# A change to a kernel

A Trainium2 kernel in raw Bass. Each change is traced through the code before it is run; then its result is given, and at the end why.

## The inputs

From the reference program:

~~~python
kernel_name = 'mk_audio_tower_d1_tok_audfeat256_r4_9af0e5'
~~~

The reference program's inputs, by name, type and shape:

~~~text
x: float32 [128, 125, 64]
L0_tok_w: float32 [5, 1, 64]
L0_tok_b: float32 [64]
L0_tok_gamma: float32 [64]
L0_tok_beta: float32 [64]
L0_tok_alpha: float32 [64]
L0_attn_A_log: float32 [16]
L0_attn_D_param: float32 [64]
L0_attn_scale: float32 [64]
L0_attn_W_dt: float32 [64, 64]
L0_attn_b_dt: float32 [64]
L0_attn_W_B: float32 [16, 64]
L0_attn_b_B: float32 [16]
L0_attn_W_C: float32 [16, 64]
L0_attn_b_C: float32 [16]
L0_ffn_Wr: float32 [64, 64]
L0_ffn_br: float32 [64]
L0_ffn_W1: float32 [64, 64, 128]
L0_ffn_b1: float32 [64, 128]
L0_ffn_W2: float32 [64, 128, 64]
L0_ffn_b2: float32 [64, 64]
~~~

## The kernel

This version passes the check below. Parts that the changes do not touch are left out, as marked.

~~~python
from contextlib import ExitStack
import concourse.bass as bass
from concourse import mybir
F32 = mybir.dt.float32
I32 = mybir.dt.int32
U32 = mybir.dt.uint32
ALU = mybir.AluOpType
ACT = mybir.ActivationFunctionType
ET = mybir.EngineType
AX_X = mybir.AxisListType.X
P = 128
T_IN = 125
C = 64
TAPS = 5
L = 63
GL = 7
NG = L // GL
CHUNKS = 3
GPC = NG // CHUNKS
CL = GL * GPC
SL = 16
NSL = -(-L // SL)
PL = 8
NPL = -(-L // PL)
PUT = 3
PN = 2
N = 16
S = L + 1
DC = 16
NDC = C // DC
U = DC * S
BANK = 512
E = 64
HID = 128
TOK = P * L
ROW = 68
TILES = L + E - 1
PAIRS = TILES // 2
# ... lines 39 to 45 stand in the diff
DT_RESTART = 1e18
NPROJ = C + 2 * N
H_CR, HCP_CR, ADD_CR, G_CR, H2_CR = 4, 2, 2, 1, 1
RING = 4
WRING = 7
YRING = 4
WROW = HID + C + 1
OUT = 3 * C
CQ = -(-L // 8)
IDS = 32
def slab(n):
# ... lines 57 to 62 stand in the diff
    return k + 1 - dve_upto(k)
class Chain:
    def __init__(self, eng, sem, at=0):
        self.eng, self.sem, self.at = eng, sem, at
    def link(self, ins):
        ins.then_inc(self.sem, 1)
        self.at = self.at + 1
        self.eng.wait_ge(self.sem, self.at)
def build(nc, x, w, b, gamma, beta, alpha, A_log, D_param, scale, W_dt, b_dt, W_B, b_B, W_C, b_C,
          Wr, br, W1, b1, W2, b2, out):
# ... lines 73 to 75 left out
    with ExitStack() as ctx:
        def sb(name, shape, dt=F32):
            return ctx.enter_context(nc.sbuf_tensor(name, shape, dt))
        def sem(name):
            return ctx.enter_context(nc.semaphore(name))
        XPAIRS = L + 2
        x_w1 = sb("x_w1", [P, XPAIRS * P])
        hg = sb("hg", [P, L, C])
        xp1 = sb("xp1", [P, L, ROW])
        dt_t = sb("dt_t", [P, C * S])
        xt = sb("xt", [P, XPAIRS * P])
        us_lg = sb("us_lg", [P, C * S])
        bc = sb("bc", [P, 2 * N, S])
        w_ring = sb("w_ring", [P, 4, U])
        hh_ring = sb("hh_ring", [P, 5, U])
        ident = sb("ident", [P, P])
        ident2 = sb("ident2", [P, C])
        ones = sb("ones", [P, P])
        tri = sb("tri", [P, P])
        wconv = sb("wconv", [P, 3, C])
        wcol = sb("wcol", [P, 3])
# ... lines 97 to 103 stand in the diff
        eps = sb("eps", [P, 3])
        stats = sb("stats", [P, NG, 6])
        gn = sb("gn", [P, 5])
        pad_rows = sb("pad_rows", [P, 2 * UNIT * C])
        mx = sb("mx", [P, L, 8])
        mi = sb("mi", [P, L, 8], U32)
# ... lines 110 to 116 stand in the diff
        lsm = sb("lsm", [P, 7, L])
        gate2 = sb("gate2", [P, L])
        row_i = sb("row_i", [P, 4, L], I32)
        slot_i = sb("slot_i", [P, 2, L], I32)
        tile_no_i = sb("tile_no_i", [P, 1], I32)
        tile_no = sb("tile_no", [P, 1])
# ... lines 123 to 125 left out
        uT = xt[0:C + 1, 0:3 * GL * P].rearrange("p (k n) -> p k n", k=3)
        dt = dt_t[:, :]
        up = xt[:, C * S:2 * C * S]
        us3 = us_lg[:, :].rearrange("p (d s) -> p d s", s=S)
        logits = us_lg[:, 0:L * E].rearrange("p (l e) -> p l e", e=E)
        hh_flat = hh_ring[:, :, :].rearrange("p k n -> p (k n)")
        gtmp = hh_flat[:, 0:2 * SL * C].rearrange("p (k l d) -> p k l d", k=2, d=C)
        h_gamma = xt[:, 0:L * C].rearrange("p (l d) -> p l d", d=C)
# ... lines 134 to 146 stand in the diff
        w_in = x_w1[:, 0:o].rearrange("p (k t n) -> p k t n", k=WRING, n=WROW)
        rows_in = x_w1[:, o:o + RING * UNIT * P].rearrange("p (k q n) -> p k q n", k=RING, n=P)
        o += RING * UNIT * P
        xT_e = x_w1[:, o:o + 2 * P].rearrange("p (k n) -> p k n", k=2)
        o += 2 * P
        hT_e = x_w1[:, o:o + 4 * P].rearrange("p (k t n) -> p k t n", k=2, n=P)
        o += 4 * P
        y_e = x_w1[:, o:o + YRING * 2 * C].rearrange("p (k t d) -> p k t d", k=YRING, d=C)
        y1 = xt[:, 0:L * C].rearrange("p (l d) -> p l d", d=C)
        y2 = xt[:, L * C:2 * L * C].rearrange("p (l d) -> p l d", d=C)
        ps = ctx.enter_context(nc.psum_tensor("ps", [P, 8, BANK], F32))
        def banks(a, n):
            return ps[:, a:a + n, :].rearrange("p k n -> p (k n)")
        s_x = [sem(f"s_x{g}") for g in range(NG)]
# ... lines 161 to 165 left out
        s_moew = sem("s_moew")
        s_pack = sem("s_pack")
        s_padw = sem("s_padw")
        s_zero = sem("s_zero")
# ... lines 170 to 179 left out
        s_dve = sem("s_dve")
# ... lines 181 to 194 left out
        s_uTc = sem("s_uTc")
# ... lines 196 to 210 left out
        s_h = sem("s_h")
        s_hcv = sem("s_hcv")
        s_hcp = sem("s_hcp")
        s_skip = sem("s_skip")
        s_add = sem("s_add")
# ... lines 216 to 221 stand in the diff
        s_stat = sem("s_stat")
        s_std = sem("s_std")
        s_nmr = sem("s_nmr")
        s_ln2 = sem("s_ln2")
        s_cnt = sem("s_cnt")
        s_tot = sem("s_tot")
# ... lines 228 to 231 left out
        s_slot = sem("s_slot")
        s_disp = [sem(f"s_disp{k}") for k in range(2)]
# ... lines 234 to 243 left out
        s_yl = [[sem(f"s_yl{k}_{g}") for g in range(NG)] for k in range(2)]
# ... lines 245 to 256 left out
        def settle(eng):
            eng.sem_inc(s_settled, 1)
# ... lines 259 to 264 left out
        def _(sp):
            flat = x.rearrange("b t c -> b (t c)")
            cut = [0] + [min((2 * GL * (g + 1) + 2), T_IN) for g in range(NG - 1)] + [T_IN]
            sp.dma_start(wcol[0:C, 0:1], w[4, 0, :].rearrange("(c a) -> c a", a=1)).then_inc(s_wcol, 16)
            for g in range(NG):
                a, z = cut[g] * C, cut[g + 1] * C
                sp.dma_start(x_w1[:, P + a:P + z], flat[:, a:z]).then_inc(s_x[g], 16)
            for v in range(2):
                half = slice(v * C, (v + 1) * C)
                sp.dma_start(wst[0:C, half], W_dt).then_inc(s_wproj, 16)
                sp.dma_start(wst[C:C + N, half], W_B).then_inc(s_wproj, 16)
                sp.dma_start(wst[C + N:NPROJ, half], W_C).then_inc(s_wproj, 16)
            for g in range(NG):
                sp.wait_ge(s_x[g], 16)
                sp.sem_inc(s_xready, 1)
            sp.wait_ge(s_pool, 5)
            for k in range(2):
                sp.dma_start(sorted_rows[k].rearrange("(p j t) r -> p j (t r)", p=P, t=2 * UNIT),
                             pad_rows[:, :].unsqueeze(1).broadcast_to([P, UNITS, 2 * UNIT * C])
                             ).then_inc(s_padw, 16)
            for k in range(2):
# ... lines 286 to 293 stand in the diff
            sp.dma_start(packed[:, :, HID + C:WROW], b1.unsqueeze(2), allow_slow_non_contiguous=True).then_inc(s_pack, 16)
            sp.wait_ge(s_zero, 7)
            for t in range(2):
                sp.dma_start(b2w[t * C:(t + 1) * C, t * C:(t + 1) * C], b2).then_inc(s_b2, 16)
            def load_weights(h, q, es):
                n = h * PAIRS + q
                if n >= WRING:
                    sp.wait_ge(s_yb, n - WRING + 1)
                for t in range(2):
                    sp.dma_start(w_in[:, n % WRING, t, :], packed[bass.ds(es[t], 1), :, :].rearrange("a p n -> (a p) n")
                                 ).then_inc(s_win[n % WRING], 16)
            def load_rows(h, u):
                n = h * UNITS + u
                if n >= RING:
                    g, v = (n - RING) // UNITS, (n - RING) % UNITS
                    sp.wait_ge(s_rT, g * PAIRS + min(UNIT * (v + 1), PAIRS))
# ... lines 310 to 312 left out
            sp.wait_ge(s_pack, 16 * 4)
            sp.wait_ge(s_xT, NG)
            u = 0
            for n in range(2 * PAIRS):
                h, q = n // PAIRS, n % PAIRS
                ahead = min(n - WRING + 2 + 2 * UNIT, 2 * PAIRS - 1)
                while n >= WRING and u <= unit_of(ahead) and (u < UNITS or n >= PAIRS):
                    if u % UNITS == 0:
                        sp.wait_ge(s_disp[u // UNITS], 16 * L)
                    load_rows(u // UNITS, u % UNITS)
                    u = u + 1
                if q == 0:
                    sp.wait_ge(s_tei, h + 1)
# ... lines 326 to 329 left out
            for g in range(NG):
                sp.wait_ge(s_fin, g + 1)
                sp.dma_start(out[:, g * GL:(g + 1) * GL, :], hg[:, g * GL:(g + 1) * GL, :]
                             ).then_inc(s_out, 16)
            sp.wait_ge(s_out, 16 * NG)
        @block.gpsimd
        def _(pool):
# ... lines 337 to 353 left out
            for g in range(NG):
                span = slice(GL * g, GL * (g + 1))
# ... lines 356 to 363 left out
            def normalise(g):
                m = slice(eight(g).stop - PN, eight(g).stop)
                scale, shift = (lsm[:, i, m].unsqueeze(2).broadcast_to([P, PN, C]) for i in (5, 6))
                pool.wait_ge(s_nm, PL * g // SL + 1)
                ch.link(pool.tensor_tensor(xn[:, m, :], hg[:, m, :], scale, ALU.mult))
                pool.tensor_tensor(xn[:, m, :], xn[:, m, :], shift, ALU.add).then_inc(s_lnq, 1)
            def scaled(n):
                m = slab(n)
                pool.wait_ge(s_ln, min(2 * n + 2, NPL))
                pool.wait_ge(s_lnq, min(2 * n + 2, NPL))
# ... lines 374 to 387 left out
            def make_w(c, k):
                if k == 0:
                    pool.wait_ge(s_up, c + 1)
                pool.wait_ge(s_h, c * N + k + 1)
                settle(pool)
                pool.tensor_tensor(w_ring[:, k % 4, :].rearrange("p (d s) -> p d s", s=S),
                                   up3[:, bass.ds(c * DC, DC), :],
                                   bc[:, k:k + 1, :].broadcast_to([P, DC, S]), ALU.mult).then_inc(s_w, 1)
            def chunk(c, last):
                for k in range(N):
# ... lines 398 to 401 left out
                    if not (last and k == N - 1):
                        pool.wait_ge(s_h, c * N + k + 1 + H_CR)
                        pool.wait_ge(s_add, c * (N + 1) + k + ADD_CR)
                        pool.tensor_tensor(hc_buf(k), h_buf(k),
                                           bc[:, N + k:N + k + 1, :].broadcast_to([P, DC, S]),
                                           ALU.mult).then_inc(s_hcp, 1)
            pool.wait_ge(s_bdiv, 1)
            make_w(0, 0)
            pool.wait_ge(s_up, 2)
            make_w(0, 1)
            pool.wait_ge(s_up, NDC)
# ... lines 413 to 429 stand in the diff
                for l in range(L):
                    pool.indirect_dma_start(
                        out=y[:, l, :], out_offset=None, in_=expert_out[k],
                        in_offset=bass.IndirectOffsetOnAxis(ap=slot_i[:, k, l:l + 1], axis=0)
                    ).then_inc(s_yl[k][l // GL], 16)
        @block.tensor
        def _(pe):
            def x_transposes(g, k):
                pe.wait_ge(s_xready, g + 1)
                t = banks(2 * k, 2)
                for j in range(GL):
                    last = pe.transpose(t[:, j * P:(j + 1) * P],
                                        x_w1[:, (GL * g + 1 + j) * P:(GL * g + 2 + j) * P], ident[:, :])
                last.then_inc(s_xT, 1)
            def conv(g, k):
                o = ps[:, 6 + [0, 1, 0][k], :]
                for j in range(GL + 2):
                    lo, hi = max(j - 2, 0), min(j, GL - 1)
                    m = lo - (j - 2)
                    last = pe.matmul(o[:, lo * C:(hi + 1) * C], xt[:, (GL * g + j) * P:(GL * g + j + 1) * P],
                                     wconv[:, m:m + hi - lo + 1, :],
                                     start=(j == 0), stop=(j == GL + 1), skip_group_check=True)
                last.then_inc(s_conv, 1)
            pe.wait_ge(s_ident, 1)
            pe.wait_ge(s_zero, 4)
# ... lines 455 to 457 left out
            for g in range(NG):
# ... lines 459 to 463 left out
                pe.wait_ge(s_xTc, min(g + 2, NG))
# ... lines 465 to 468 left out
            pe.transpose(ps[:, 0, 0:NPROJ], wst[:, :], ident[0:NPROJ, 0:NPROJ]).then_inc(s_wT, 1)
            pe.wait_ge(s_wcat, 2)
            pe.wait_ge(s_zero, 6)
            pe.wait_ge(s_y, NG)
            def project(g):
                pe.wait_ge(s_uTc, g + 1)
                if g >= 2:
                    pe.wait_ge(s_projc, g - 1)
                for j in range(PL // 2):
                    a = NPROJ * 2 * (j % 2)
                    last = pe.matmul(ps[:, 4 + 2 * (g % 2) + j // 2, a:a + 2 * NPROJ], uP[:, g % PUT, j * P:(j + 1) * P],
                                     wcat[:, :], start=True, stop=True)
                last.then_inc(s_proj, 1)
            for g in range(NPL):
                pe.wait_ge(s_ln, g + 1)
                pe.wait_ge(s_lnq, g + 1)
                if g >= 2:
                    pe.wait_ge(s_uTc, g - 1)
                for j in range(PL // 2):
                    a = (PL * g + 2 * j) * C
                    last = pe.transpose(ps[:, g % 2, j * P:(j + 1) * P], xn_flat[:, a:a + P], ident[:, :])
                last.then_inc(s_uT, 1)
# ... lines 491 to 493 left out
            pe.wait_ge(s_up, NDC)
            def ssm_sums(c, last):
                pe.wait_ge(s_h2, c + H2_CR)
                half = DC // 2
                for k in range(-1, N):
                    if k < 0:
                        pe.wait_ge(s_skip, DC * (c + 1))
                    elif last and k == N - 1:
                        pe.wait_ge(s_hcv, 1)
                    else:
                        pe.wait_ge(s_hcp, c * N + k + 1 + HCP_CR)
                    buf = 4 if k < 0 else 2 + k % 2
                    for i in range(2):
                        ins = pe.matmul(ps[:, i, :], ident[:, :], hh_ring[:, buf, i * BANK:(i + 1) * BANK],
                                        start=(k < 0), stop=(k == N - 1), skip_group_check=True)
                    ins.then_inc(s_add, 1)
                    if k < 0:
                        for i in range(2):
                            pe.matmul(ps[:, i, :].rearrange("p (d s) -> p d s", s=S)[:, :, 1:S], ident[:, :],
                                      hg[:, :, bass.ds(c * DC + i * half, half)].rearrange("p l d -> p d l"),
                                      start=False, stop=False, skip_group_check=True)
# ... lines 515 to 547 stand in the diff
            def rows_T(n):
                u = unit_of(n)
                if n % PAIRS % UNIT == 0:
                    pe.wait_ge(s_rows[u % RING], 16 * (u // RING + 1))
                pe.transpose(ps[:, n % 2, 0:P], rows_in[:, u % RING, n % PAIRS % UNIT, :], ident[:, :]).then_inc(s_rT, 1)
            def hidden(n):
                pe.wait_ge(s_win[n % WRING], 32 * (n // WRING + 1))
                pe.wait_ge(s_rTc, n + 1)
                for t in range(2):
                    last = pe.matmul(ps[:, 2 + 2 * (n % 2) + t, 0:P], w_in[t * C:(t + 1) * C, n % WRING, t, 0:HID],
                                     xT_e[t * C:(t + 1) * C, n % 2, :], start=True, stop=True)
                last.then_inc(s_hid, 1)
            def outputs(n):
# ... lines 561 to 564 left out
                for t in range(2):
                    last = pe.matmul(ps[:, 6 + n % 2, t * OUT:(t + 1) * OUT], hT_e[:, n % 2, t, :],
                                     w_in[:, n % WRING, t, 0:OUT], start=True, stop=True)
                last.then_inc(s_yps, 1)
# ... lines 569 to 579 left out
            def bias_of(q):
# ... lines 581 to 583 left out
                for j in range(4):
                    last = pe.matmul(ps[:, 4 + q % 2, j * P:(j + 1) * P], cT[:, q % 2, j * P:(j + 1) * P], b2w[:, :],
                                     start=True, stop=True)
                last.then_inc(s_cb, 1)
            for q in range(CQ):
# ... lines 589 to 591 left out
                for j in range(4):
                    last = pe.transpose(ps[:, q % 2, j * P:(j + 1) * P],
                                        comb[0][:, 8 * q + 2 * j:8 * q + 2 * j + 2, :].rearrange("p l e -> p (l e)"), ident[:, :])
                last.then_inc(s_cT, 1)
# ... lines 596 to 599 left out
        def _(act):
# ... lines 601 to 630 left out
            def normalise(g):
                act.wait_ge(s_nm, PL * g // SL + 1)
                for l in range(PL * g, eight(g).stop - PN):
                    last = act.activation(xn[:, l, :], hg[:, l, :], ACT.Identity, scale=lsm[:, 5, l:l + 1],
# ... lines 635 to 664 left out
            for h in range(2):
# ... lines 666 to 669 left out
                for c in (2 * h, 2 * h + 1):
                    act.activation(r0[c], parts[c][0], ACT.Exp, scale=-1.0).then_inc(s_r0, 1)
            act.wait_ge(s_acols, 4)
            def sum_out(c):
                act.wait_ge(s_add, (c + 1) * (N + 1) + ADD_CR)
                settle(act)
                act.activation(hg[:, :, bass.ds(c * DC, DC)].rearrange("p l d -> p d l"),
                               banks(0, 2).rearrange("p (d s) -> p d s", s=S)[:, :, 1:S], ACT.Copy
                               ).then_inc(s_h2, 1)
# ... lines 679 to 685 left out
            def exps(c, behind):
                for k in range(N):
                    d = dt[:, bass.ds(c * U, U)]
                    act.wait_ge(s_g, c * N + k + G_CR)
# ... lines 690 to 692 left out
                    act.activation(banks(6, 2), d, ACT.Tanh, scale=a_exp[:, 2, k:k + 1]).then_inc(s_th, 1)
                    act.wait_ge(s_h, c * N + k - 1 + H_CR)
# ... lines 695 to 697 left out
                    act.activation(banks(2 + 2 * (k % 2), 2), d, ACT.Exp, scale=a_exp[:, 1, k:k + 1]
                                   ).then_inc(s_dA, 1)
                    if k == 2 and behind:
                        sum_out(c - 1)
                    if k == 4 and c + 1 < NDC:
                        act.wait_ge(s_add, c * (N + 1) + 1 + ADD_CR)
                    if 4 <= k < 4 + DC // 2 and c + 1 < NDC:
                        skip(c + 1, 2 * (k - 4))
# ... lines 706 to 746 stand in the diff
                act.wait_ge(s_rT, n + 1)
                act.activation(xT_e[:, n % 2, :], ps[:, n % 2, 0:P], ACT.Copy).then_inc(s_rTc, 1)
            def relu_A(n):
                act.wait_ge(s_hid, n + 1)
                if n >= 2:
                    act.wait_ge(s_yps, n - 1)
                act.activation(hT_e[:, n % 2, 0, :], ps[:, 2 + 2 * (n % 2), 0:P], ACT.Relu,
# ... lines 754 to 771 left out
            for q in range(CQ):
# ... lines 773 to 775 left out
                act.activation(cT[:, q % 2, :], ps[:, q % 2, :], ACT.Copy).then_inc(s_cTc, 1)
        @block.vector
        def _(dve):
            ch = Chain(dve, s_dve)
            dve.memset(x_w1[:, 0:P], 0.0).then_inc(s_zero, 1)
            dve.memset(xt[:, 0:P], 0.0).then_inc(s_zero, 1)
# ... lines 782 to 788 stand in the diff
                dve.sem_inc(s, n)
            dve.memset(wcol[C:P, 0:1], 0.0).then_inc(s_dve, 1)
            dve.memset(eps[:, 0:1], EPS_GN).then_inc(s_dve, 1)
            dve.memset(eps[:, 1:2], EPS_LN).then_inc(s_dve, 1)
            dve.memset(eps[:, 2:3], 1.0).then_inc(s_dve, 1)
            dve.memset(dt.rearrange("p (d s) -> p d s", s=S)[:, :, 0:1], DT_RESTART).then_inc(s_dve, 1)
            dve.memset(bc[:, :, 0:1], 0.0).then_inc(s_dve, 1)
            ch.at = 6
            ch.link(dve.memset(xn[:, L, :], 0.0))
# ... lines 798 to 804 left out
            with dve.Fori(0, CHUNKS) as c:
                for k in range(GPC):
# ... lines 807 to 809 left out
                    dve.tensor_tensor(y, ps[:, 6 + [0, 1, 0][k], 0:GL * C].rearrange("p (l d) -> p l d", d=C),
                                      vecs[:, 0:1, :].broadcast_to([P, GL, C]), ALU.add).then_inc(s_y, 1)
                    dve.wait_ge(s_y, g + 1)
                    dve.bn_stats(stats[:, bass.ds(g, 1), :].rearrange("p a s -> p (a s)"),
                                 y.rearrange("p l d -> p (l d)")).then_inc(s_dve, 1)
            ch.at = 8 + NG
            dve.wait_ge(s_dve, ch.at)
# ... lines 817 to 821 left out
            dve.tensor_scalar(ps[:, 2, C:2 * C], vecs[:, 3, :], -1.0, None, ALU.add).then_inc(s_dve, 1)
# ... lines 823 to 826 left out
            dve.wait_ge(s_hgamma, NG)
            def group_norm(n):
# ... lines 829 to 834 left out
                dve.scalar_tensor_tensor(out=t, in0=h, scalar=0.0, in1=alpha_1.broadcast_to([P, w, C]),
                                         op0=ALU.min, op1=ALU.mult).then_inc(s_neg, 1)
# ... lines 837 to 851 left out
            def factors(n):
# ... lines 853 to 855 left out
                dve.scalar_tensor_tensor(out=lsm[:, 6, m], in0=mean2[:, m], scalar=-0.5, in1=lsm[:, 5, m],
                                         op0=ALU.mult, op1=ALU.mult).then_inc(s_nm, 1)
            def projected(g):
# ... lines 859 to 861 left out
                for i, (k0, k1, w) in enumerate(cuts):
                    a = 1 + PL * g + 4 * k0
                    span = slice(a, a + (k1 - k0) * w)
                    bias = b_proj[:, :].unsqueeze(2).unsqueeze(3).broadcast_to([P, NPROJ, k1 - k0, w])
                    dve.tensor_tensor(dt3[:, :, span].rearrange("p n (k m) -> p n k m", m=w), t[:, 0:C, k0:k1, 0:w],
                                      bias[:, 0:C], ALU.add).then_inc(s_dve, 1)
                    ch.at = ch.at + 1
                    last = dve.tensor_tensor(bc[:, :, span].rearrange("p n (k m) -> p n k m", m=w), t[:, C:NPROJ, k0:k1, 0:w],
                                             bias[:, C:NPROJ], ALU.add)
                    if i + 1 < len(cuts):
                        last.then_inc(s_dve, 1)
                        ch.at = ch.at + 1
                last.then_inc(s_projc, 1)
            def magnitudes(n):
                m = slab(n)
                dve.wait_ge(s_dve, ch.at)
# ... lines 878 to 894 left out
            dve.wait_ge(s_projc, NPL)
            dve.wait_ge(s_acols, 1)
            dve.tensor_scalar(a_exp[:, 1, :], a_exp[:, 0, :], -1.0, None, ALU.mult).then_inc(s_acols, 1)
            dve.tensor_scalar(a_exp[:, 2, :], a_exp[:, 0, :], -0.5, None, ALU.mult).then_inc(s_acols, 1)
            dve.reciprocal(a_exp[:, 3, :], a_exp[:, 0, :]).then_inc(s_acols, 1)
            dve.wait_ge(s_acols, 4)
# ... lines 901 to 907 stand in the diff
                ch.link(dve.scalar_tensor_tensor(out=d, in0=d, scalar=0.0, in1=t, op0=ALU.max, op1=ALU.add))
                dve.tensor_scalar(d, d, DT_MIN, None, ALU.max).then_inc(s_dt, 1)
            dve.wait_ge(s_dt, NDC)
            for c, (t, d, v, u) in enumerate(parts):
                r = banks(6 - 2 * c, 2)
                dve.wait_ge(s_r0, c + 1)
                ch.link(dve.tensor_tensor(t, d, r, ALU.mult))
                ch.link(dve.scalar_tensor_tensor(out=r, in0=t, scalar=-2.0, in1=r, op0=ALU.add, op1=ALU.mult))
                dve.tensor_tensor(v, r, u, ALU.mult).then_inc(s_up, 1)
            def times_tanh(i, k):
# ... lines 918 to 920 left out
                dve.tensor_tensor(wv, banks(6, 2), wv, ALU.mult).then_inc(s_g, 1)
            def times_c(c, k):
                dve.wait_ge(s_h, c * N + k + 1 + H_CR)
                dve.wait_ge(s_add, c * (N + 1) + k + ADD_CR)
                dve.tensor_tensor(hc_buf(k), h_buf(k), bc[:, N + k:N + k + 1, :].broadcast_to([P, DC, S]),
                                  ALU.mult).then_inc(s_hcv, 1)
            def ssm_chunk(c, last):
                for k in range(N):
# ... lines 929 to 935 left out
                    if k + 1 < N or not last:
                        times_tanh(i + 1, k + 1)
                    dve.wait_ge(s_hcp, c * N + k - 1 + HCP_CR)
                    dve.wait_ge(s_b, i + 1)
                    dve.tensor_tensor_scan(hh_ring[:, k % 2, :], dA, wv, 0.0, ALU.mult, ALU.add
                                           ).then_inc(s_h, 1)
                if last:
                    times_c(c, N - 1)
            times_tanh(0, 0)
# ... lines 945 to 958 stand in the diff
                ch.at = ch.at + 2
                ch.link(dve.tensor_tensor(lsm[:, 1, span], even, odd, ALU.subtract))
                ch.link(dve.scalar_tensor_tensor(out=lsm[:, 1, span], in0=lsm[:, 1, span], scalar=C / 4.0,
# ... lines 962 to 1007 stand in the diff
                dve.tensor_scalar(i[:, 1], i[:, 0], 7, 2 * UNIT - 1, ALU.logical_shift_right, ALU.bitwise_and
                                  ).then_inc(s_dve, 1)
                dve.tensor_scalar(i[:, 2], i[:, 0], P - 1, 3, ALU.bitwise_and, ALU.logical_shift_left
                                  ).then_inc(s_dve, 1)
                dve.tensor_scalar(i[:, 3], i[:, 0], 10, 10, ALU.logical_shift_right, ALU.logical_shift_left
                                  ).then_inc(s_dve, 1)
                ch.at = ch.at + 3
                dve.wait_ge(s_dve, ch.at)
# ... lines 1016 to 1031 stand in the diff
                                          ALU.logical_shift_right))
                ch.link(dve.tensor_copy(tiles, small_i[:, :]))
                ch.link(dve.tensor_tensor_scan(ends, tiles, zero, 0.0, ALU.add, ALU.add))
                ch.link(dve.tensor_tensor(before, ends, tiles, ALU.subtract))
# ... lines 1036 to 1067 stand in the diff
            ch.link(dve.tensor_scalar(top[:, 4, :], top[:, 1, :], 1.0, None, ALU.add))
            ch.link(dve.reciprocal(top[:, 5, :], top[:, 4, :]))
            ch.link(dve.tensor_tensor(gate2[:, :], top[:, 1, :], top[:, 5, :], ALU.mult))
            def relu_B(n):
                dve.wait_ge(s_hid, n + 1)
                dve.tensor_scalar(hT_e[:, n % 2, 1, :], ps[:, 3 + 2 * (n % 2), 0:P],
                                  w_in[:, n % WRING, 1, HID + C:WROW], 0.0, ALU.add, ALU.max
# ... lines 1075 to 1088 left out
            for k in range(2):
                dve.memset(comb[k][:, L, :], 0.0).then_inc(s_dve, 1)
                ch.at = ch.at + 1
                for l in range(L):
                    last = dve.tensor_scalar(comb[k][:, l, :], iota_e[:, :], top[:, 2 + k, l:l + 1], gates[k][:, l:l + 1],
                                             ALU.is_equal, ALU.mult)
                    last.then_inc(s_dve, 1)
                ch.at = ch.at + L
            dve.wait_ge(s_dve, ch.at)
            for q in range(CQ):
                span = slice(8 * q, 8 * (q + 1))
                dve.tensor_tensor(comb[0][:, span, :], comb[0][:, span, :], comb[1][:, span, :], ALU.add
                                  ).then_inc(s_comb, 1)
            def gate_rows(k, g):
                span = slice(GL * g, GL * (g + 1))
# ... lines 1104 to 1137 left out
~~~

## The check

Each version is built for the chip and then run in the instruction-level simulator with its race detector on. The run must end, and the outputs must be finite and agree with the reference within bounds. A version can fail by a data race, a semaphore race, a deadlock, NaN or inf, wrong values, a read of memory that it has not written, or a refusal by the build. The simulator fills memory that was never written with NaN and refuses most reads of bytes that still belong to an earlier tile.

## Change 1, to the kernel above

~~~diff
--- before.py
+++ after.py
@@ -39,7 +39,12 @@
 UNIT = 4
 UNITS = -(-PAIRS // UNIT)
 UROWS = 2 * UNIT * P
-CUTS = (0, 1, 4, NG)
+QG = 8
+NQ = -(-L // QG)
+QCUTS = (0, 1, 4, NQ)
+PARTS = ((0, 8), (8, 24), (24, 40), (40, L))
+RUNS = ((0, 32), (32, 56), (56, L))
+QN = 3
 EPS_GN = 0.001
 EPS_LN = 1e-05
 DT_MIN = 1e-19
@@ -57,6 +62,12 @@
     return slice(SL * n, min(SL * (n + 1), L))
 def eight(g):
     return slice(PL * g, min(PL * (g + 1), L))
+def span_of(g):
+    return slice(QG * g, min(QG * (g + 1), L))
+def part_of(g):
+    return [QG * g < z for a, z in PARTS].index(True)
+def run_of(g):
+    return [QG * g < z for a, z in RUNS].index(True)
 def unit_of(n):
     return (n // PAIRS) * UNITS + (n % PAIRS) // UNIT
 def pool_upto(k):
@@ -97,7 +108,8 @@
         wst = sb("wst", [NPROJ, 2 * C])
         wcat = sb("wcat", [P, 2 * NPROJ])
         b_proj = sb("b_proj", [P, NPROJ])
-        wr = sb("wr", [C + 1, P])
+        wr = sb("wr", [P, P])
+        br_b = sb("br_b", [P, E])
         vecs = sb("vecs", [P, 6, C])
         a_log = sb("a_log", [P, N])
         a_exp = sb("a_exp", [P, 4, N])
@@ -110,7 +122,7 @@
         top = sb("top", [P, 7, L])
         iota_e = sb("iota_e", [P, E])
         iota_e_i = sb("iota_e_i", [P, E], I32)
-        seg = sb("seg", [P, 3, CHUNKS, E])
+        seg = sb("seg", [P, 2, len(RUNS), E])
         small = sb("small", [P, 7, E])
         small_i = sb("small_i", [P, E], I32)
         lstat = sb("lstat", [P, L, 6])
@@ -134,13 +146,15 @@
         xn_flat = xp1[:, :, :].rearrange("p l r -> p (l r)")
         xn = xn_flat[:, 0:(L + 1) * C].rearrange("p (l d) -> p l d", d=C)
         uP = x_w1[:, 0:PUT * PL // 2 * P].rearrange("p (k n) -> p k n", k=PUT)
-        mask = [v.rearrange("p (c e l) -> p c e l", c=CHUNKS, l=CL)
-                for v in (hh_flat[:, 0:E * L], xt[:, C * S:C * S + E * L])]
+        def runs(v):
+            return [v[:, E * a:E * z].rearrange("p (e l) -> p e l", e=E) for a, z in RUNS]
+        mask = [runs(v) for v in (hh_flat[:, 0:E * L], xt[:, C * S:C * S + E * L])]
         w_flat = w_ring[:, :, :].rearrange("p k n -> p (k n)")
         tmp = w_flat
         tmp3 = tmp.rearrange("p (d s) -> p d s", s=S)
         dt3 = dt.rearrange("p (d s) -> p d s", s=S)
-        rank = [v.rearrange("p (c e l) -> p c e l", c=CHUNKS, l=CL) for v in (w_flat[:, 0:E * L], xt[:, 0:E * L])]
+        rank = [runs(v) for v in (w_flat[:, 0:E * L], xt[:, 0:E * L])]
+        nT = xt[:, 0:3 * BANK].rearrange("p (k n) -> p k n", k=3)
         comb = [v.rearrange("p (l e) -> p l e", e=E) for v in (us_lg[:, 0:(L + 1) * E], hh_flat[:, 0:(L + 1) * E])]
         cT = w_flat[:, 0:2 * BANK].rearrange("p (k n) -> p k n", k=2)
         o = WRING * 2 * WROW
@@ -216,6 +230,8 @@
         s_h2 = sem("s_h2")
         s_lg = sem("s_lg")
         s_lgc = sem("s_lgc")
+        s_lgr = sem("s_lgr")
+        s_ln2q = sem("s_ln2q")
         s_ediff = sem("s_ediff")
         s_eexp = sem("s_eexp")
         s_gate = sem("s_gate")
@@ -286,8 +302,10 @@
                 sp.dma_start(expert_out[k].rearrange("(u p t) d -> u p t d", p=P, t=2 * UNIT)[UNITS - 1, :, TILES % (2 * UNIT):, :],
                              pad_rows[:, 0:(2 * UNIT - TILES % (2 * UNIT)) * C].rearrange("p (t d) -> p t d", d=C)
                              ).then_inc(s_padw, 16)
-            sp.dma_start(wr[0:C, 0:E], Wr).then_inc(s_moew, 16)
-            sp.dma_start(wr[C:C + 1, 0:E], br.rearrange("(a e) -> a e", a=1)).then_inc(s_moew, 16)
+            sp.wait_ge(s_zero, 6)
+            for t in range(2):
+                sp.dma_start(wr[t * C:(t + 1) * C, t * E:(t + 1) * E], Wr).then_inc(s_moew, 16)
+            sp.dma_start(br_b[:, :], br.rearrange("(a e) -> a e", a=1).broadcast_to([P, E])).then_inc(s_moew, 16)
             for s in range(2):
                 sp.dma_start(packed[:, s * C:(s + 1) * C, 0:HID], W1).then_inc(s_pack, 16)
             sp.dma_start(packed[:, :, HID:HID + C], W2).then_inc(s_pack, 16)
@@ -413,17 +431,31 @@
             with pool.Fori(0, NDC - 1) as c:
                 chunk(c, False)
             chunk(NDC - 1, True)
+            pool.wait_ge(s_moew, 16 * 3)
+            def normalise2(g):
+                m = slice(span_of(g).stop - QN, span_of(g).stop)
+                scale, shift = (lsm[:, i, m].unsqueeze(2).broadcast_to([P, QN, C]) for i in (5, 6))
+                pool.wait_ge(s_nmr, part_of(g) + 1)
+                ch.link(pool.tensor_tensor(xn[:, m, :], hg[:, m, :], scale, ALU.mult))
+                pool.tensor_tensor(xn[:, m, :], xn[:, m, :], shift, ALU.add).then_inc(s_ln2q, 1)
+            def add_bias(g):
+                v = logits[:, span_of(g), :]
+                pool.wait_ge(s_lgr, g + 1)
+                pool.tensor_tensor(v, v, br_b[:, :].unsqueeze(1).broadcast_to([P, v.shape[1], E]), ALU.add
+                                   ).then_inc(s_lgc, 1)
+            normalise2(0)
+            for g in range(1, NQ):
+                normalise2(g)
+                add_bias(g - 1)
+            add_bias(NQ - 1)
             pool.wait_ge(s_padw, 64)
             for k in range(2):
                 for l in range(L):
-                    if l % GL == 0:
-                        if k == 0:
-                            pool.wait_ge(s_ln2, l // GL + 1)
-                    if l % GL == 0 and l // GL in CUTS:
-                        pool.wait_ge(s_slot, (len(CUTS) - 1) * k + 1 + CUTS.index(l // GL))
+                    if l % QG == 0 and l // QG in QCUTS:
+                        pool.wait_ge(s_slot, (len(QCUTS) - 1) * k + 1 + QCUTS.index(l // QG))
                     pool.indirect_dma_start(
                         out=sorted_rows[k], out_offset=bass.IndirectOffsetOnAxis(ap=slot_i[:, k, l:l + 1], axis=0),
-                        in_=xp1[:, l, 0:C], in_offset=None).then_inc(s_disp[k], 16)
+                        in_=xn[:, l, :], in_offset=None).then_inc(s_disp[k], 16)
             for k, y in enumerate((y1, y2)):
                 for j in range(YRING):
                     pool.wait_ge(s_st[j], 16 * (((k + 1) * PAIRS + YRING - 1 - j) // YRING))
@@ -515,33 +547,39 @@
             with pe.Fori(0, NDC - 1) as c:
                 ssm_sums(c, False)
             ssm_sums(NDC - 1, True)
-            pe.wait_ge(s_moew, 16 * 2)
-            pe.wait_ge(s_h2, NDC + H2_CR)
+            pe.wait_ge(s_moew, 16 * 3)
+            pe.wait_ge(s_h2, NDC - 1 + len(PARTS) + H2_CR)
             def logits_of(g):
                 pe.wait_ge(s_uTc, NPL + g + 1)
                 if g >= 2:
-                    pe.wait_ge(s_lgc, g - 1)
-                t = banks(4 + 2 * (g % 2), 2)
-                for j in range(GL):
-                    last = pe.matmul(t[:, j * P:(j + 1) * P], uT[:, g % GPC, j * P:(j + 1) * P], wr[:, :],
+                    pe.wait_ge(s_lgr, g - 1)
+                for j in range(QG // 2):
+                    last = pe.matmul(ps[:, 4 + g % 2, j * P:(j + 1) * P], nT[:, g % 3, j * P:(j + 1) * P], wr[:, :],
                                      start=True, stop=True)
                 last.then_inc(s_lg, 1)
-            for g in range(NG):
+            for g in range(NQ):
                 pe.wait_ge(s_ln2, g + 1)
+                pe.wait_ge(s_ln2q, g + 1)
                 if g >= 2:
                     pe.wait_ge(s_uTc, NPL + g - 1)
-                t = banks(2 * (g % 2), 2)
-                for j in range(GL):
-                    last = pe.transpose(t[0:C + 1, j * P:(j + 1) * P], xp1[:, g * GL + j, 0:C + 1], ident[:, :])
+                for j in range(QG // 2):
+                    l = QG * g + 2 * j
+                    last = pe.transpose(ps[:, g % 2, j * P:(j + 1) * P], xn[:, l:l + 2, :].rearrange("p l d -> p (l d)"),
+                                        ident[:, :])
                 last.then_inc(s_uT, 1)
-                if g > 0:
-                    logits_of(g - 1)
-            logits_of(NG - 1)
+                if g != 1:
+                    logits_of(max(g - 1, 0))
+            logits_of(NQ - 1)
+            pe.wait_ge(s_uTc, NPL + NQ)
             for k in range(2):
-                pe.wait_ge(s_cnt, k + 1)
-                pe.wait_ge(s_uTc, NPL + NG)
-                pe.matmul(ps[:, 0, 0:E], ones[:, :], small[:, 0, :], start=True, stop=True).then_inc(s_tot, 1)
-                pe.matmul(ps[:, 1, 0:E], tri[:, :], small[:, 0, :], start=True, stop=True).then_inc(s_tot, 1)
+                for c in range(len(RUNS)):
+                    first, last = c == 0, c == len(RUNS) - 1
+                    pe.wait_ge(s_cnt, len(RUNS) * k + c + 1)
+                    one = pe.matmul(ps[:, 0, 0:E], ones[:, :], seg[:, 0, c, :], start=first, stop=last)
+                    two = pe.matmul(ps[:, 1, 0:E], tri[:, :], seg[:, 0, c, :], start=first, stop=last)
+                    if last:
+                        one.then_inc(s_tot, 1)
+                        two.then_inc(s_tot, 1)
                 pe.wait_ge(s_te, k + 1)
                 pe.transpose(ps[0:1, 2, 0:P], tile_e[:, k:k + 1], ident[:, :]).then_inc(s_teT, 1)
             pe.wait_ge(s_tei, 2)
@@ -706,41 +744,47 @@
                         skip(c + 1, 2 * (k - 4) + 1)
             for c in range(NDC):
                 exps(c, c > 0)
-            sum_out(NDC - 1)
+            act.wait_ge(s_add, NDC * (N + 1) + ADD_CR)
+            for a, z in PARTS:
+                act.activation(hg[:, a:z, (NDC - 1) * DC:C].rearrange("p l d -> p d l"),
+                               banks(0, 2).rearrange("p (d s) -> p d s", s=S)[:, :, 1 + a:1 + z], ACT.Copy
+                               ).then_inc(s_h2, 1)
             def std(c):
-                span = slice(CL * c, CL * (c + 1))
+                span = slice(*PARTS[c])
                 act.wait_ge(s_stat, c + 1)
                 act.activation(lsm[:, 4, span], lsm[:, 3, span], ACT.Sqrt, scale=1.0 / C, bias=eps[:, 1:2]
                                ).then_inc(s_std, 1)
             def norm(g):
-                act.wait_ge(s_nmr, g // GPC + 1)
-                for l in range(GL * g, GL * (g + 1)):
-                    last = act.activation(xp1[:, l, 0:C], hg[:, l, :], ACT.Identity, scale=lsm[:, 5, l:l + 1],
+                act.wait_ge(s_nmr, part_of(g) + 1)
+                for l in range(QG * g, span_of(g).stop - QN):
+                    last = act.activation(xn[:, l, :], hg[:, l, :], ACT.Identity, scale=lsm[:, 5, l:l + 1],
                                           bias=lsm[:, 6, l:l + 1])
                 last.then_inc(s_ln2, 1)
-            def uT2_copy(g):
+            def nT_copy(g):
                 act.wait_ge(s_uT, NPL + g + 1)
-                if g >= GPC:
-                    act.wait_ge(s_lg, g - GPC + 1)
-                act.activation(uT[:, g % GPC, :], banks(2 * (g % 2), 2)[0:C + 1, 0:GL * P], ACT.Copy
-                               ).then_inc(s_uTc, 1)
+                if g >= 3:
+                    act.wait_ge(s_lg, g - 2)
+                act.activation(nT[:, g % 3, :], ps[:, g % 2, :], ACT.Copy).then_inc(s_uTc, 1)
             def logits_copy(g):
+                n = span_of(g).stop - QG * g
                 act.wait_ge(s_lg, g + 1)
-                act.activation(logits[:, GL * g:GL * (g + 1), :],
-                               banks(4 + 2 * (g % 2), 2)[:, 0:GL * P].rearrange("p (l n) -> p l n", n=P)[:, :, 0:E],
-                               ACT.Copy
-                               ).then_inc(s_lgc, 1)
+                act.activation(logits[:, span_of(g), :], ps[:, 4 + g % 2, 0:n * E].rearrange("p (l e) -> p l e", e=E),
+                               ACT.Copy).then_inc(s_lgr, 1)
             std(0)
             norm(0)
-            for g in range(NG + 1):
-                if g % GPC == 0 and g // GPC + 1 < CHUNKS:
-                    std(g // GPC + 1)
-                if g + 1 < NG:
-                    norm(g + 1)
-                if g < NG:
-                    uT2_copy(g)
-                if g > 0:
-                    logits_copy(g - 1)
+            std(1)
+            nT_copy(0)
+            logits_copy(0)
+            norm(1)
+            std(2)
+            nT_copy(1)
+            for g in range(2, NQ):
+                norm(g)
+                if g == 3:
+                    std(3)
+                logits_copy(g - 1)
+                nT_copy(g)
+            logits_copy(NQ - 1)
             act.wait_ge(s_ediff, 1)
             act.activation(top[:, 1, :], top[:, 0, :], ACT.Exp).then_inc(s_eexp, 1)
             def xT_copy(n):
@@ -782,7 +826,7 @@
             dve.memset(xt[:, (L + 1) * P:(L + 2) * P], 0.0).then_inc(s_zero, 1)
             dve.memset(x_w1[:, P + T_IN * C:(L + 2) * P], 0.0).then_inc(s_zero, 1)
             dve.memset(wcat[:, :], 0.0).then_inc(s_zero, 1)
-            dve.memset(wr[:, E:P], 0.0).then_inc(s_zero, 1)
+            dve.memset(wr[:, :], 0.0).then_inc(s_zero, 1)
             dve.memset(b2w[:, :], 0.0).then_inc(s_zero, 1)
             for s, n in ((s_h, H_CR), (s_hcp, HCP_CR), (s_g, G_CR), (s_h2, H2_CR),
                          (s_add, ADD_CR)):
@@ -901,7 +945,6 @@
             dve.tensor_tensor(bc[:, 0:N, :], bc[:, 0:N, :], a_exp[:, 3, :].unsqueeze(2).broadcast_to([P, N, S]),
                               ALU.mult).then_inc(s_bdiv, 1)
             dve.wait_ge(s_us, NSL)
-            ch.link(dve.memset(xp1[:, :, C:C + 1], 1.0))
             parts = [[v[:, c * U:(c + 1) * U] for v in (tmp, dt, up, us_lg)] for c in range(NDC)]
             for c, (t, d, v, u) in enumerate(parts):
                 dve.wait_ge(s_lnp, c + 1)
@@ -945,14 +988,17 @@
             with dve.Fori(0, NDC - 1) as c:
                 ssm_chunk(c, False)
             ssm_chunk(NDC - 1, True)
-            dve.wait_ge(s_h2, NDC + H2_CR)
             dve.wait_ge(s_consts, 3)
+            iota_p, zero_p = ps[:, 6, 0:E], ps[:, 6, E:E + 1]
+            base_p = ps[:, 3, 0:len(RUNS) * E].rearrange("p (c e) -> p c e", e=E)
             def stats_of(c):
-                for l in range(CL * c, CL * (c + 1)):
+                a, z = PARTS[c]
+                dve.wait_ge(s_h2, NDC - 1 + c + 1 + H2_CR)
+                for l in range(a, z):
                     dve.bn_stats(lstat[:, l, :], hg[:, l, :]).then_inc(s_dve, 1)
-                ch.at = ch.at + CL
+                ch.at = ch.at + z - a
                 dve.wait_ge(s_dve, ch.at)
-                span = slice(CL * c, CL * (c + 1))
+                span = slice(a, z)
                 even, odd = lstat[:, span, 1], lstat[:, span, 4]
                 dve.tensor_tensor(lsm[:, 0, span], even, odd, ALU.add).then_inc(s_dve, 1)
                 dve.tensor_tensor(lsm[:, 2, span], lstat[:, span, 2], lstat[:, span, 5], ALU.add).then_inc(s_dve, 1)
@@ -962,46 +1008,54 @@
                                                  in1=lsm[:, 1, span], op0=ALU.mult, op1=ALU.mult))
                 dve.tensor_tensor(lsm[:, 3, span], lsm[:, 1, span], lsm[:, 2, span], ALU.add).then_inc(s_stat, 1)
             def scales_of(c):
-                span = slice(CL * c, CL * (c + 1))
+                span = slice(*PARTS[c])
                 dve.wait_ge(s_std, c + 1)
                 ch.link(dve.reciprocal(lsm[:, 5, span], lsm[:, 4, span]))
                 dve.scalar_tensor_tensor(out=lsm[:, 6, span], in0=lsm[:, 0, span], scalar=-0.5, in1=lsm[:, 5, span],
                                          op0=ALU.mult, op1=ALU.mult).then_inc(s_nmr, 1)
-            stats_of(0)
-            for c in range(CHUNKS):
-                if c + 1 < CHUNKS:
-                    stats_of(c + 1)
-                scales_of(c)
             dve.tensor_copy(iota_e[:, :], iota_e_i[:, :]).then_inc(s_dve, 1)
             dve.tensor_copy(tile_no[:, :], tile_no_i[:, :]).then_inc(s_dve, 1)
             ch.at = ch.at + 2
+            stats_of(0)
+            ch.link(dve.tensor_copy(iota_p, iota_e[:, :]))
+            ch.link(dve.memset(zero_p, 0.0))
+            scales_of(0)
+            stats_of(1)
+            scales_of(1)
+            stats_of(2)
+            cnt, base = (seg[:, i] for i in range(2))
+            tot01, tiles, ends, before, zero, under = (small[:, i, :] for i in range(6))
+            ch.link(dve.memset(zero, 0.0))
             def rank_of(k, c):
-                span = slice(CL * c, CL * (c + 1))
-                ch.link(dve.tensor_copy(top[:, 2 + k, span], mi[:, span, k]))
-                m = mask[k][:, c]
-                flat = m.rearrange("p e l -> p (e l)")
-                iota, other = (iota_e[:, :], flat) if k == 0 else (iota_p, zero_p.broadcast_to([P, E * CL]))
-                ch.link(dve.tensor_tensor(m, iota.unsqueeze(2).broadcast_to([P, E, CL]),
-                                          top[:, 2 + k:3 + k, span].broadcast_to([P, E, CL]), ALU.is_equal))
-                ch.link(dve.tensor_tensor_scan(rank[k][:, c].rearrange("p e l -> p (e l)"), flat, other, 0.0,
-                                               ALU.add, ALU.max if k == 0 else ALU.add))
-            def choose(c):
-                for g in range(GPC * c, GPC * (c + 1)):
-                    dve.wait_ge(s_lgc, g + 1)
-                    for l in range(GL * g, GL * (g + 1)):
-                        dve.max(mx[:, l, :], logits[:, l, :]).then_inc(s_dve, 1)
-                    ch.at = ch.at + GL
-                    dve.wait_ge(s_dve, ch.at)
-                    for l in range(GL * g, GL * (g + 1)):
-                        dve.max_index(mi[:, l, :], mx[:, l, :], logits[:, l, :]).then_inc(s_dve, 1)
-                    ch.at = ch.at + GL
+                a, z = RUNS[c]
+                n = z - a
+                ch.link(dve.tensor_copy(top[:, 2 + k, a:z], mi[:, a:z, k]))
+                m, r = mask[k][c], rank[k][c]
+                ch.link(dve.tensor_tensor(m, iota_p.unsqueeze(2).broadcast_to([P, E, n]),
+                                          top[:, 2 + k:3 + k, a:z].broadcast_to([P, E, n]), ALU.is_equal))
+                ch.link(dve.tensor_tensor_scan(r.rearrange("p e l -> p (e l)"), m.rearrange("p e l -> p (e l)"),
+                                               zero_p.broadcast_to([P, E * n]), 0.0, ALU.add, ALU.add))
+                dve.tensor_copy(cnt[:, c, 0:1], r[:, 0:1, n - 1]).then_inc(s_dve, 1)
+                dve.tensor_tensor(cnt[:, c, 1:E], r[:, 1:E, n - 1], r[:, 0:E - 1, n - 1], ALU.subtract).then_inc(s_dve, 1)
+                ch.at = ch.at + 2
                 dve.wait_ge(s_dve, ch.at)
-                rank_of(0, c)
-            upto, cnt, base = (seg[:, i] for i in range(3))
-            tot, tot01, tiles, ends, before, zero, under = (small[:, i, :] for i in range(7))
-            ch.link(dve.memset(zero, 0.0))
-            iota_p, zero_p = ps[:, 6, 0:E], ps[:, 6, E:E + 1]
-            base_p = ps[:, 3, 0:CHUNKS * E].rearrange("p (c e) -> p c e", e=E)
+                dve.sem_inc(s_cnt, 1)
+                ch.link(dve.tensor_tensor(base[:, c], cnt[:, c], r[:, :, n - 1], ALU.subtract))
+                if c > 0:
+                    ch.link(dve.tensor_tensor(base[:, c], base[:, c], cnt[:, 0] if c == 1 else tot01, ALU.add))
+                if c == 1:
+                    ch.link(dve.tensor_tensor(tot01, cnt[:, 0], cnt[:, 1], ALU.add))
+            def choose(g):
+                v = span_of(g)
+                dve.wait_ge(s_lgc, g + 1)
+                for l in range(v.start, v.stop):
+                    dve.max(mx[:, l, :], logits[:, l, :]).then_inc(s_dve, 1)
+                ch.at = ch.at + v.stop - v.start
+                dve.wait_ge(s_dve, ch.at)
+                for l in range(v.start, v.stop):
+                    dve.max_index(mi[:, l, :], mx[:, l, :], logits[:, l, :]).then_inc(s_dve, 1)
+                ch.at = ch.at + v.stop - v.start
+                dve.wait_ge(s_dve, ch.at)
             def rows_of(k, a, z):
                 i = row_i[:, :, a:z]
                 ch.link(dve.tensor_copy(i[:, 0], top[:, 6, a:z]))
@@ -1016,16 +1070,6 @@
                 ch.link(dve.tensor_tensor(i[:, 1], i[:, 1], i[:, 2], ALU.bitwise_or))
                 dve.tensor_tensor(slot_i[:, k, a:z], i[:, 1], i[:, 3], ALU.bitwise_or).then_inc(s_slot, 1)
             def place(k):
-                ch.link(dve.tensor_copy(upto, rank[k][:, :, :, CL - 1]))
-                dve.tensor_copy(cnt[:, :, 0:1], upto[:, :, 0:1]).then_inc(s_dve, 1)
-                ch.at = ch.at + 1
-                ch.link(dve.tensor_tensor(cnt[:, :, 1:E], upto[:, :, 1:E], upto[:, :, 0:E - 1], ALU.subtract))
-                ch.link(dve.tensor_tensor(tot01, cnt[:, 0], cnt[:, 1], ALU.add))
-                dve.tensor_tensor(tot, tot01, cnt[:, 2], ALU.add).then_inc(s_cnt, 1)
-                ch.link(dve.tensor_tensor(base, cnt, upto, ALU.subtract))
-                dve.tensor_tensor(base[:, 1], base[:, 1], cnt[:, 0], ALU.add).then_inc(s_dve, 1)
-                dve.tensor_tensor(base[:, 2], base[:, 2], tot01, ALU.add).then_inc(s_dve, 1)
-                ch.at = ch.at + 2
                 dve.wait_ge(s_tot, 2 * k + 2)
                 ch.link(dve.tensor_scalar(small_i[:, :], ps[:, 0, 0:E], float(P - 1), None, ALU.add))
                 ch.link(dve.tensor_scalar(small_i[:, :], small_i[:, :], P.bit_length() - 1, None,
@@ -1036,32 +1080,38 @@
                 ch.link(dve.scalar_tensor_tensor(out=before, in0=before, scalar=float(P), in1=ps[:, 1, 0:E],
                                                  op0=ALU.mult, op1=ALU.add))
                 ch.link(dve.scalar_tensor_tensor(out=base_p, in0=base, scalar=-1.0,
-                                                 in1=before.unsqueeze(1).broadcast_to([P, CHUNKS, E]),
+                                                 in1=before.unsqueeze(1).broadcast_to([P, len(RUNS), E]),
                                                  op0=ALU.add, op1=ALU.add))
-                for g in range(NG):
-                    c, a = g // GPC, GL * (g % GPC)
-                    m = mask[k][:, c, :, a:a + GL]
-                    span = slice(GL * g, GL * (g + 1))
-                    r = ps[:, 4 + g % 2, 0:E * GL].rearrange("p (e l) -> p e l", l=GL)
-                    ch.link(dve.tensor_tensor(r, base_p[:, c].unsqueeze(2).broadcast_to([P, E, GL]),
-                                              rank[k][:, c, :, a:a + GL], ALU.add))
+                for g in range(NQ):
+                    v = span_of(g)
+                    c, n = run_of(g), v.stop - v.start
+                    a = v.start - RUNS[c][0]
+                    m = mask[k][c][:, :, a:a + n]
+                    r = ps[:, 4 + g % 2, 0:E * n].rearrange("p (e l) -> p e l", l=n)
+                    ch.link(dve.tensor_tensor(r, base_p[:, c].unsqueeze(2).broadcast_to([P, E, n]),
+                                              rank[k][c][:, :, a:a + n], ALU.add))
                     ch.link(dve.tensor_tensor(m, r, m, ALU.mult))
-                    ch.link(dve.tensor_reduce(top[:, 6, span], m.rearrange("p e l -> p l e"), AX_X, ALU.add))
-                    if g + 1 in CUTS[1:]:
-                        rows_of(k, GL * CUTS[CUTS.index(g + 1) - 1], GL * (g + 1))
+                    ch.link(dve.tensor_reduce(top[:, 6, v], m.rearrange("p e l -> p l e"), AX_X, ALU.add))
+                    if g + 1 in QCUTS:
+                        rows_of(k, QG * QCUTS[QCUTS.index(g + 1) - 1], v.stop)
                 ch.link(dve.tensor_scalar(under, ends, tile_no[:, 0:1], None, ALU.is_le))
                 dve.tensor_reduce(tile_e[:, k:k + 1], under, AX_X, ALU.add).then_inc(s_te, 1)
                 dve.wait_ge(s_teT, k + 1)
                 dve.tensor_scalar(te[:, k * P:(k + 1) * P], ps[0:1, 2, 0:P], float(E - 1), None, ALU.min
                                   ).then_inc(s_tei, 1)
-                dve.wait_ge(s_slot, (len(CUTS) - 1) * (k + 1))
-            for c in range(CHUNKS):
-                choose(c)
-            ch.link(dve.tensor_copy(iota_p, iota_e[:, :]))
-            ch.link(dve.memset(zero_p, 0.0))
+                dve.wait_ge(s_slot, (len(QCUTS) - 1) * (k + 1))
+            for g in range(NQ):
+                choose(g)
+                if g == 0:
+                    scales_of(2)
+                    stats_of(3)
+                if g == 1:
+                    scales_of(3)
+                if span_of(g).stop == RUNS[run_of(g)][1]:
+                    rank_of(0, run_of(g))
             place(0)
             dve.tensor_tensor(top[:, 0, :], mx[:, :, 1], mx[:, :, 0], ALU.subtract).then_inc(s_ediff, 1)
-            for c in range(CHUNKS):
+            for c in range(len(RUNS)):
                 rank_of(1, c)
             place(1)
             dve.wait_ge(s_eexp, 1)
~~~

### Trace

**1. Hunks in order.**
- Constants: QG=8, NQ=8, QCUTS=(0,1,4,8), PARTS, RUNS, QN=3, and `span_of`, `part_of`, `run_of`.
- SBUF: `wr` grows to 128 partitions, `br_b` is new, `seg` goes from 3 to 2 planes. `mask` and `rank` become lists of run views; `nT` is `xt[:, 0:1536]`.
- New semaphores `s_lgr`, `s_ln2q`.
- SP: waits `s_zero` 6, then three `s_moew` DMAs.
- Pool: `normalise2`, `add_bias`; dispatch reads `xn`, and its `s_ln2` wait is gone.
- PE: paired transposes (banks 0/1), block-diagonal logits (banks 4/5), totals accumulated over runs.
- ACT: the last `sum_out` is split into four PARTS, with a new schedule.
- DVE: full `wr` memset, the ones column removed, iota in bank 6 earlier, `rank_of` makes counts, `place` is shorter.

**2. Index maps.** Groups start at 0,8,...,56; group 7 has 7 rows. `part_of` gives 0,1,1,2,2,3,3,3. PARTS boundaries 8, 24, 40 are group boundaries. `run_of` gives 0,0,0,0,1,1,1,2, and RUNS end at groups 3, 6 and 7. E*z is at most 4032, inside `w_flat` (4096), `hh_flat` (5120) and the `xt` views. SBUF grows by 256 B for `br_b` and loses 768 B in `seg`.

**3. Setup of wr.** DVE's zero memsets count x_w1, xt, xt tail, x_w1 tail, wcat, wr, b2w: `wr` is number 6. SP's `sp.wait_ge(s_zero, 6)` precedes both quadrant DMAs, so the wider memset cannot erase the weights. Three DMAs give 48, and PE and Pool both wait `16 * 3`, the full total. The quadrants are disjoint.

**4. Is the odd last row defined?** Group 7, j=3 transposes `xn[:, 62:64, :]`. Row 63 is `xn[:, L, :]`, set by `ch.link(dve.memset(xn[:, L, :], 0.0))`. The removed memset at `xp1[:, :, C:C+1]` was the write that would have landed inside dense `xn`. New writers stop at row 62, and 64*64=4096 fits in 63*68=4284. All 512 columns of the transposed bank are written before `nT_copy`.

**5. Layout of logits.** The transpose of [128, 2 rows x 64] gives partition (t,d). With block-diagonal `wr`, output column is t*64+e, so column 128j+64t+e is row 2j+t, expert e. `logits_copy` reads 0:n*E in that order (448 for group 7). Pool then adds `br_b`; every operand is SBUF, as the GPSIMD page of the Trainium skill demands.

**6. Credits on s_h2.** Credit 1, three middle `sum_out` calls, then four parts: total 8. PE waits NDC-1+4+1 = 8 before reusing banks 0/1. DVE `stats_of(0)` waits 5 and `stats_of(3)` waits 8. ACT waits `NDC * (N + 1) + ADD_CR`, the old value for c=3. Part writes touch rows a:z only, so stats on rows 0:8 do not meet the write to 8:24. The last drain no longer calls `settle`; the printed lines show increments of `s_settled` and no wait on it. Lines 259 to 264 are left out.

**7. Can the four engines block one another?**
- ACT: std0, norm0, std1, nT0, lc0, norm1, std2, nT1, then norm g, lc g-1, nT g, with std3 in g=3.
- DVE: stats0, scales0, stats1, scales1, stats2, choose0, scales2, stats3, choose1, scales3.
- Pool: n0, n1, b0, n2, b1, ...

First trip: n1 and norm1 need `s_nmr` 2, and `scales_of(1)` needs `s_std` 2, which ACT raises before nT0. choose0 needs b0, which needs lc0, which needs `logits_of(0)`; that is issued in PE trip 0 because `g != 1` holds.
At g=2: `logits_of(1)` follows transposes 2, needing norm2 (ahead of lc1) and n2 (ahead of b1).
At g=3: norm3 and n3 need `s_nmr` 3. scales2 follows choose0, which needs only b0, and `s_std` 3 comes from std2, already fed by stats2. std3 needs stats3, which comes after scales2 and before choose1.
Last: norm5 needs `s_nmr` 4. scales3 needs choose1, hence b1, and that is complete by then. lc6 needs `logits_of(6)` after transposes 7, which need norm7 and n7, both ahead of lc6 and b6. No cycle exists.

**8. Ring reuse.** Transposes g wait `s_uTc` NPL+g-1, meaning nT_copy(g-2) has read that bank. `nT_copy(g)` waits `s_lg` g-2, so logits_of(g-3) has read slot g%3. `logits_of(g)` waits `s_lgr` g-1, so logits_copy(g-2) is done. Group 7 gives NPL+6, 5 and 6: each exact.

**9. Normalisation.** ACT takes five rows (four in group 7), Pool the final three, disjoint. Pool's add reads its product behind `ch.link`, a wait for that product's completion. `lsm` 5 is linked before the instruction that raises `s_nmr`. `hg` reaches Pool through `s_h2`, then DVE, then `s_nmr`.

**10. Dispatch without s_ln2.** Does the DMA read settled `xn`? Slots come from `place(0)`, after all eight chooses. Each choose waits `s_lgc`, which follows `s_lgr`, `s_lg`, and PE's waits on both `s_ln2` and `s_ln2q`. All rows, Pool's own included, are complete before the first `s_slot`. The thresholds are 3k+1, 3k+2, 3k+3 at g=0, 1, 4; `rows_of` covers 0:8, 8:32, 32:63. This holds.

**11. Counts and bases.** The scan adds m and then 0, running over (e,l). cnt is the difference of run ends; base = cnt - end, the negative prefix. Run 1 adds cnt0, then tot01 is formed; run 2 adds tot01. `place` subtracts 1 and adds `before`. This reproduces the removed formula. `sem_inc(s_cnt, 1)` stands after `dve.wait_ge(s_dve, ch.at)`, so both cnt writes have landed.

**12. Totals on PE.** Waits are 3k+c+1: 1,2,3 then 4,5,6. Banks 0 and 1 each hold one group, start at c=0, stop at c=2; separate banks, so neither clears the other's written-bits. Could k=1 overwrite counts or totals in use? `rank_of(1, 0)` follows `place(0)`, which waited `s_tot` 2 and read banks 0/1. `s_cnt` 4 comes later. ACT's last bank read is covered by `s_uTc` NPL+NQ.

**13. Early PSUM constants.** Bank 6 held Tanh output, consumed by DVE itself before the scans. `iota_p` is written after `stats_of(0)`, while PE and ACT use banks 0, 1, 4, 5. Bank 3 is DVE's alone then. `place` uses 4/5 after `s_lgc` 8; r is 64*8=512 words, one bank. Each DVE instruction has at most one PSUM tensor input. PE's expert matmuls start after `s_tei` 2, past the last use of `iota_p` and of bank 3.

**14. Overlays.** `nT` shares `xt` with `rank[1]`, but `rank_of(1, 0)` follows `s_tot` 2, after the last logits matmul in PE order. `mask[0]` over `hh_ring` and `rank[0]` over `w_ring` start after the final `s_add`, seen through `s_h2`.

**15. Forecast.** No fault was found. The riskiest new access is the dispatch read of `xn` without its direct wait, closed by the `s_slot` chain through `pe.wait_ge(s_ln2q, g + 1)`. What remains is the dropped `settle` and the deferred `one.then_inc`, neither contradicted by a printed line. The forecast is a pass.

Verdict before the run: it passes the check (chance of passing: 84 in 100).

### Result

The version passed the check.

## Why change 1 passed

A near version deadlocked:

~~~text
DeadlockException: Deadlock detected!
simulate(): machine quiescent with 41 timeline(s) still parked — deadlock:
  core 0 I-137: parked on SemWait { wait: SyncWait { sync_type: semaphore, id: 181, ant_name: Some("s_tei"), wait_mode: sem_ge_imm, wait_value: Some(1), wait_reg: None }, receive_overhead_ns: 0 }
  core 0 I-2494: parked on SemWait { wait: SyncWait { sync_type: semaphore, id: 167, ant_name: Some("s_lgr"), wait_mode: sem_ge_imm, wait_value: Some(1), wait_reg: None }, receive_overhead_ns: 35 }
[cut]
~~~

From that version to this one:

~~~diff
--- before.py
+++ after.py
@@ -568,6 +568,6 @@
                                         ident[:, :])
                 last.then_inc(s_uT, 1)
-                if g > 0:
-                    logits_of(g - 1)
+                if g != 1:
+                    logits_of(max(g - 1, 0))
             logits_of(NQ - 1)
             pe.wait_ge(s_uTc, NPL + NQ)
~~~

The riskiest place is where ACT and PE interleave at the start. ACT issues `nT_copy(0)`, `logits_copy(0)`, `norm(1)` in that order, and `logits_copy(0)` waits for `s_lg` 1. PE must therefore finish `logits_of(0)` without needing `norm(1)`. It does: in trip g=0 the line `if g != 1:` lets `logits_of(max(g - 1, 0))` run with argument 0, before PE meets `pe.wait_ge(s_ln2, g + 1)` for g=1. Trip 1 issues no logits, and trips 2 to 7 issue groups 1 to 6. The call after the loop issues group 7, so each group runs once.

The near version had `if g > 0:` with `logits_of(g - 1)`. There PE waits for `s_ln2` 2 before issuing `logits_of(0)`. ACT raises `s_ln2` to 2 only in `norm(1)`, behind `logits_copy(0)`, which waits for `s_lg` 1. That is a closed cycle.

The message fits. I-2494 is parked on `s_lgr` 1, the increment from `logits_copy(0)`. It is likely Pool's `add_bias(0)`, since PE's own wait for that value lies in `logits_of(2)`, out of reach. I-137, parked on `s_tei` 1, is downstream. The cut message does not print the ACT and PE waits.

The deciding rule comes from the code: each engine takes its waits in program order, so no wait may depend on an increment issued later behind it.

The trace in hindsight. The forecast was right. Step 7 decided it: it notes that `logits_of(0)` "is issued in PE trip 0 because `g != 1` holds", the exact line in which the near version differs. Step 15 ranks the dispatch read of `xn` as the riskiest access, while the near run shows the PE and ACT order to be a break that really occurred. Step 6 rested partly on left-out lines for `settle`; the pass shows the simulator accepts its absence at the last drain. It likewise accepts the later `one.then_inc` of step 15. Neither result settles anything about a chip.

To carry over. When a software pipeline is re-ordered across two in-order engines, walk the first trips of both queues and check that the consumer's first wait is met by work the producer issues before it needs anything queued behind that wait. Then count that the shifted loop still issues each group exactly once.
